# Cross-attention, then a top-8 mixture-of-experts layer with a shared expert

A Trainium2 kernel in raw Bass, and a series of changes to it. Each change is traced through the code, then its result is given.

The kernel works through tokens in chunks of 512, two per batch entry, with a `Fori` loop over `B - 1` entries and the last entry written out after it. Within a chunk each compute engine steps through `NE` experts; at fixed steps it also runs attention, layer norm and routing for the chunk that follows. TensorE multiplies in three passes over high and low halves of the operands, ScalarE makes the high halves and the exponentials and tanh, VectorE makes the low halves, softmax maxima and reciprocals, statistics and top-8, and Pool computes the inverse roots and scales each expert's hidden tile. All order between engines comes from semaphores; in the chunks `upto` derives their counts from the loop variable, with `FREE` = 2 added in advance where a two-slot buffer starts empty. The sync queue loads `x`, stages the weights and stores `x2`.

## The inputs

The reference program's inputs, by name, type and shape:

~~~text
x: float32 [4, 1024, 256]
ctx_1024: float32 [4, 154, 256]
mask_SxS2_bk0: bool [1024, 154]
L0_xattn_Wq: float32 [256, 256]
L0_xattn_bq: float32 [256]
L0_xattn_Wk: float32 [256, 256]
L0_xattn_bk: float32 [256]
L0_xattn_Wv: float32 [256, 256]
L0_xattn_bv: float32 [256]
L0_ffn_gate_w: float32 [16, 256]
L0_ffn_w_gate: float32 [16, 256, 128]
L0_ffn_w_up: float32 [16, 256, 128]
L0_ffn_w_down: float32 [16, 128, 256]
L0_ffn_sw_gate: float32 [256, 128]
L0_ffn_sw_up: float32 [256, 128]
L0_ffn_sw_down: float32 [128, 256]
~~~

## The kernel

This version passes the check below. Parts that the changes do not touch are left out, as marked.

~~~python
from contextlib import ExitStack
import concourse.bass as bass
from concourse import mybir
ALU = mybir.AluOpType
ACT = mybir.ActivationFunctionType
AX_X = mybir.AxisListType.X
F32 = mybir.dt.float32
F32R = mybir.dt.float32r
U32 = mybir.dt.uint32
U8 = mybir.dt.uint8
P = 128
LN_EPS = 1e-5
NORM_EPS = 1e-12
MASKED = -3e38
HI, LO = 0, 1
def xattn_moe_kernel(nc, x, ctx, mask, Wq, bq, Wk, bk, Wv, bv, gate_w, w_gate, w_up, w_down,
                     sw_gate, sw_up, sw_down, out):
    B, S, D = x.shape
    KEYS = ctx.shape[1]
    E, _, H = w_gate.shape
    TOK = 512
    TILES = TOK // P
    CHUNKS = B * S // TOK
    KD = D // P
    NE = E + 1
    TAIL = KEYS - P
    STACK = 96
    CKEYS = B * KEYS
    CT = -(-CKEYS // P)
    HALF = CKEYS // 2
    WCOLS = 2 * KD * H + D
    UP0, DN0 = KD * H, 2 * KD * H
    SCALE = float(D) ** -0.5
# ... lines 34 to 38 left out
    with ExitStack() as stack:
        def sb(name, shape, dt=F32):
            return stack.enter_context(nc.sbuf_tensor(name, shape, dt))
        def sem(name):
            return stack.enter_context(nc.semaphore(name))
        W = sb("W", [P, NE, 2, WCOLS], F32R)
        A = sb("A", [P, B, 2, KD, KEYS], F32R)
        Brow = sb("Brow", [2, CKEYS], F32R)
        V = sb("V", [P, B, 2, D], F32R)
        Vtail = sb("Vtail", [STACK, B, D], F32R)
        G = sb("G", [P, KD, 2 * E], F32R)
        keep = sb("keep", [P, S // P, KEYS])
        ident = sb("ident", [P, P])
        ones2 = sb("ones2", [2, P], F32R)
# ... lines 53 to 74 left out
        STAGES = 3
# ... lines 76 to 84 left out
        KT = hidden_flat[:, KD * CKEYS:2 * KD * CKEYS].rearrange("p (k c) -> p k c", k=KD)
# ... lines 86 to 98 left out
        def bank(name):
            return stack.enter_context(nc.psum_tensor(name, [P, 512], F32))
        gate_ps = [bank(f"gate_ps{i}") for i in range(2)]
        up_ps = [bank(f"up_ps{i}") for i in range(2)]
        y_ps = [bank(f"y_ps{i}") for i in range(2)]
        f_ps = [bank(f"f_ps{i}") for i in range(2)]
        ctx_loaded, w_in_loaded, small_loaded, mask_loaded, x_loaded, stored, crow_loaded = (
            sem(n) for n in ("ctx_loaded", "w_in_loaded", "small_loaded", "mask_loaded", "x_loaded", "stored",
                             "crow_loaded"))
        staged = [sem(f"staged{i}") for i in range(STAGES)]
        (consts_set, ctx_turned, ctxT_read, wq_turned, wqT_read, kt_made, kt_read, a_made, a_hi, a_lo, brow_made,
         brow_scaled, brow_split, v_made, v_hi, v_lo, gate_summed, gate_inv, gate_scaled, gate_turned, gate_split,
         keep_set, pads_set, w_hi, w_lo) = (
            sem(n) for n in ("consts_set", "ctx_turned", "ctxT_read", "wq_turned", "wqT_read", "kt_made", "kt_read",
                             "a_made", "a_hi", "a_lo", "brow_made", "brow_scaled", "brow_split", "v_made", "v_hi", "v_lo",
                             "gate_summed", "gate_inv", "gate_scaled", "gate_turned", "gate_split", "keep_set",
                             "pads_set", "w_hi", "w_lo"))
        (ln1_stats, ln1_rstd, ln1_done, t1_turned, t1_hi, t1_lo, scored, maxed, exped, rsummed, p_turned, p_hi, p_lo,
         attended, x2_made, ln2_stats, ln2_rstd, inv_norms, ln2_done, t2_turned, t2_hi, t2_lo, routed_z, z_summed,
         tanh_z, scores_set, topped, rest_set, picked, combined, c_turned, c_read, bn_step, pool_step) = (
            sem(n) for n in ("ln1_stats", "ln1_rstd", "ln1_done", "t1_turned", "t1_hi", "t1_lo", "scored", "maxed",
                             "exped", "rsummed", "p_turned", "p_hi", "p_lo", "attended", "x2_made", "ln2_stats",
                             "ln2_rstd", "inv_norms", "ln2_done", "t2_turned", "t2_hi", "t2_lo", "routed_z",
                             "z_summed", "tanh_z", "scores_set", "topped", "rest_set", "picked", "combined",
                             "c_turned", "c_read", "bn_step", "pool_step"))
        (gate_done, up_done, tanh_done, silu_done, prod_done, c_spread, h_done, h_hi, h_lo, down_done, y_read,
         y_turned, y_added) = (
            sem(n) for n in ("gate_done", "up_done", "tanh_done", "silu_done", "prod_done", "c_spread", "h_done",
                             "h_hi", "h_lo", "down_done", "y_read", "y_turned", "y_added"))
        FREE = 2
        def upto(b, hf, per, k):
            return b * (2 * per) + (per * hf + k)
        def first_chunk(b, hf):
            return isinstance(b, int) and b == 0 and hf == 0
        def wait_apart(eng, *waits):
            counts = [n if isinstance(n, int) else eng.to_reg(n) for _, n in waits]
            eng.wait_ge(consts_set, 1)
            for (what, _), n in zip(waits, counts):
                if not isinstance(n, int) or n > 0:
                    eng.wait_ge(what, n)
        def slot(hf, e):
            return (NE * hf + e) % 2
        def nxt(hf, e):
            return (hf, e) if e < NE else (hf + 1, e - NE)
        block = stack.enter_context(nc.Block())
        @block.sync
        def _(sp):
            sp.sem_inc(stored, 16 * FREE)
            sp.dma_start(ctx_in[:, 0:CT - 1, :], ctx_rows[0:(CT - 1) * P, :].rearrange("(t p) d -> p t d", p=P)) \
                .then_inc(ctx_loaded, 16)
            sp.dma_start(ctx_in[0:CKEYS - (CT - 1) * P, CT - 1, :], ctx_rows[(CT - 1) * P:CKEYS, :]) \
                .then_inc(ctx_loaded, 16)
            sp.dma_start(xin[:], x_rows[0]).then_inc(x_loaded, 16)
            for t, w in ((wk_in[:], Wk), (wq_in, Wq), (wv_in, Wv)):
                sp.dma_start(t, w.rearrange("(k p) e -> p k e", p=P)).then_inc(w_in_loaded, 16)
            sp.dma_start(bk_col[:], bk.rearrange("(k p) -> p k", p=P), allow_slow_non_contiguous=True) \
                .then_inc(small_loaded, 16)
            sp.dma_start(bq_col[:], bq.rearrange("(k p) -> p k", p=P), allow_slow_non_contiguous=True) \
                .then_inc(small_loaded, 16)
            sp.dma_start(bv_row[:], bv.rearrange("(a d) -> a d", a=1)).then_inc(small_loaded, 16)
            sp.dma_start(gw_in[:], gate_w).then_inc(small_loaded, 16)
            sp.dma_start(mask_in[:], mask.rearrange("(t p) k -> p t k", p=P)).then_inc(mask_loaded, 16)
            for e in range(NE):
                if e >= STAGES:
                    sp.wait_ge(w_hi, e - STAGES + 1)
                    sp.wait_ge(w_lo, e - STAGES + 1)
                g, u, d = (sw_gate, sw_up, sw_down) if e == 0 else (w_gate[e - 1], w_up[e - 1], w_down[e - 1])
                s = stage[:, e % STAGES, :]
                sp.dma_start(s[:, 0:UP0].rearrange("p (k h) -> p k h", k=KD), g.rearrange("(k p) h -> p k h", p=P)) \
                    .then_inc(staged[e % STAGES], 16)
                sp.dma_start(s[:, UP0:DN0].rearrange("p (k h) -> p k h", k=KD), u.rearrange("(k p) h -> p k h", p=P)) \
                    .then_inc(staged[e % STAGES], 16)
                sp.dma_start(s[:, DN0:WCOLS], d).then_inc(staged[e % STAGES], 16)
            sp.wait_ge(x2_made, 2)
            sp.dma_start(xin[:], x_rows[1]).then_inc(x_loaded, 16)
            def chunk(b, hf, load):
                if load:
                    sp.wait_ge(x2_made, upto(b, hf, 2, 4))
                    sp.dma_start(xin[:], x_rows[b * 2 + (hf + 2)]).then_inc(x_loaded, 16)
                sp.wait_ge(y_added, upto(b, hf, 2, 2 + FREE))
                sp.dma_start(out_rows[b * 2 + hf], x2[:, hf]).then_inc(stored, 16)
            with sp.Fori(0, B - 1) as b:
                chunk(b, 0, True)
                chunk(b, 1, True)
            chunk(B - 1, 0, False)
            chunk(B - 1, 1, False)
            sp.wait_ge(stored, 16 * (CHUNKS + FREE))
        @block.tensor
        def _(pe):
            mm = nc.tensor.matmul
            def three_pass(ps, pairs, first, last):
                for i, ((lh, ll), (rh, rl)) in enumerate(pairs):
                    mm(ps, lh, rh, start=first and i == 0, stop=False)
                    mm(ps, lh, rl, start=False, stop=False)
                    ins = mm(ps, ll, rh, start=False, stop=last and i == len(pairs) - 1)
                return ins
            def setup():
                pe.wait_ge(consts_set, 1)
                pe.wait_ge(ctx_loaded, 32)
                for k in range(KD):
                    for t in range(CT):
                        n = min(P, CKEYS - t * P)
                        to = gate_ps[k][:, t * P:t * P + n] if t < 4 else up_ps[k][:, 0:n]
                        ins = nc.tensor.transpose(to, ctx_in[0:n, t, k * P:(k + 1) * P], ident[0:n, 0:n])
                    ins.then_inc(ctx_turned, 1)
                pe.wait_ge(w_in_loaded, 48)
                for m in range(KD):
# ... lines 206 to 210 left out
                for m in range(KD):
                    for n in range(2):
                        to = (y_ps if m == 0 else gate_ps)[n][:, 0:HALF]
                        for k in range(KD):
                            ins = mm(to, wk_in[:, k, m * P:(m + 1) * P], ctxT[:, k, n * HALF:(n + 1) * HALF],
# ... lines 216 to 219 left out
                for k in range(KD):
                    for n in range(2):
                        to = (up_ps if k == 0 else f_ps)[n][:, 0:HALF]
                        for m in range(KD):
                            ins = mm(to, wqT[:, m, k * P:(k + 1) * P], KT[:, m, n * HALF:(n + 1) * HALF],
# ... lines 225 to 234 left out
                for bb in range(B):
# ... lines 236 to 238 left out
                    for t, (r0, n) in enumerate(((0, P), (P, TAIL))):
                        to = (gate_ps if bb % 2 == 0 else up_ps)[t][0:n, 0:D]
                        for k in range(KD):
                            mm(to, ctxT[:, k, bb * KEYS + r0:bb * KEYS + r0 + n], wv_in[:, k, :], start=k == 0,
# ... lines 243 to 251 left out
            def turn_ln(ready, turned, b, hf):
                pe.wait_ge(ready, upto(b, hf, 1, 1))
                for k in range(KD):
                    for j in range(TILES):
                        ins = nc.tensor.transpose(f_ps[k][:, j * P:(j + 1) * P], xn[:, j, k * P:(k + 1) * P], ident[:])
                    ins.then_inc(turned, 1)
            def turn_x(b, hf):
                if not first_chunk(b, hf):
                    pe.wait_ge(y_added, upto(b, hf - 1, 2, FREE))
                turn_ln(ln1_done, t1_turned, b, hf)
# ... lines 262 to 274 left out
            def turn_p(b, hf):
                pe.wait_ge(exped, upto(b, hf, TILES, TILES))
                for q, (c0, n) in enumerate(((0, P), (P, TAIL))):
                    for j in range(TILES):
                        ins = nc.tensor.transpose(f_ps[q][0:n, j * P:(j + 1) * P], att[:, j, c0:c0 + n], ident[:])
                    ins.then_inc(p_turned, 1)
            def attend(b, hf):
                pe.wait_ge(p_hi, upto(b, hf, 3, 3))
                pe.wait_ge(p_lo, upto(b, hf, 2, 2))
                par, bi = hf % 2, b + hf // 2
                for j in range(TILES):
                    to = f_ps[j // 2][:, (j % 2) * D:(j % 2 + 1) * D]
                    c = slice(j * P, (j + 1) * P)
                    three_pass(to, [((xT[:, par, HI, 0, c], xT[:, par, LO, 0, c]), (V[:, bi, HI, :], V[:, bi, LO, :]))],
                               first=True, last=False)
                    ins = mm(to, ptail[:, c], Vtail[:, bi, :], start=False, stop=True)
                    if j % 2:
                        ins.then_inc(attended, 1)
            def logits(b, hf):
                pe.wait_ge(t2_hi, upto(b, hf, 2, 2))
                pe.wait_ge(t2_lo, upto(b, hf, 2, 2))
                par = hf % 2
                for j in range(TILES):
                    o, c = j * 2 * E, slice(j * P, (j + 1) * P)
                    for k in range(KD):
                        mm(f_ps[0][:, o:o + 2 * E], xT[:, par, HI, k, c], G[:, k, :], start=k == 0, stop=False)
                    for k in range(KD):
                        ins = mm(f_ps[0][:, o:o + E], xT[:, par, LO, k, c], G[:, k, 0:E], start=False,
                                 stop=k == KD - 1)
                ins.then_inc(routed_z, 1)
            def turn_c(b, hf):
                pe.wait_ge(combined, upto(b, hf, 1, 1))
                for j in range(TILES):
                    ins = nc.tensor.transpose(f_ps[1][0:E, j * P:(j + 1) * P], cw[:, j, :], ident[:])
                ins.then_inc(c_turned, 1)
# ... lines 310 to 325 left out
            def down(b, hf, e):
                i = slot(hf, e)
                pe.wait_ge(h_hi, upto(b, hf, NE, e + 1 + FREE))
                pe.wait_ge(h_lo, upto(b, hf, NE, e + 1 + FREE))
                if e == 0:
                    pe.wait_ge(y_read, upto(b, hf, 2, FREE))
                for m in range(KD):
                    col = DN0 + m * P
                    ins = three_pass(y_ps[m][:], [((W[:, e, HI, col:col + P], W[:, e, LO, col:col + P]),
                                                   (hs[:, i, HI, :], hs[:, i, LO, :]))],
                                     first=e == 0, last=e == NE - 1)
                ins.then_inc(down_done, 1)
            def turn_y(b, hf, front):
                pe.wait_ge(y_read, upto(b, hf, 2, 2 + FREE))
                if front:
                    pe.wait_ge(c_read, upto(b, hf, 1, 2))
                else:
                    pe.wait_ge(y_added, upto(b, hf, 2, FREE))
                for j in range(TILES):
# ... lines 345 to 349 left out
            def chunk(b, hf, front, last):
                for s in range(NE):
                    down(b, hf, s)
                    if s + 3 < NE or not last:
                        gate_up(b, hf, s + 3)
                    if front:
                        if s == 1:
                            turn_x(b, hf + 1)
                        if s == 3:
                            scores(b, hf + 1)
                        if s == 6:
                            turn_p(b, hf + 1)
                        if s == 8:
                            attend(b, hf + 1)
                        if s == 11:
                            turn_ln(ln2_done, t2_turned, b, hf + 1)
                        if s == 13:
                            logits(b, hf + 1)
                        if s == 15:
                            turn_c(b, hf + 1)
                turn_y(b, hf, front)
            pe.sem_inc(down_done, FREE)
            pe.sem_inc(y_turned, FREE)
            setup()
            turn_x(0, 0)
# ... lines 375 to 391 left out
        def _(act):
            af = nc.scalar.activation
            def setup():
# ... lines 395 to 399 left out
                for m in range(KD):
                    for n in range(2):
                        act.wait_ge(kt_made, 2 * m + n + 1)
                        af(KT[:, m, n * HALF:(n + 1) * HALF], (y_ps if m == 0 else gate_ps)[n][:, 0:HALF],
                           ACT.Identity, bias=bk_col[:, m:m + 1]).then_inc(kt_read, 1)
                for k in range(KD):
                    for n in range(2):
                        act.wait_ge(a_made, 2 * k + n + 1)
                        af(A[:, 2 * n:2 * n + 2, HI, k, :],
                           (up_ps if k == 0 else f_ps)[n][:, 0:HALF].rearrange("p (b q) -> p b q", b=2),
                           ACT.Copy, scale=SCALE).then_inc(a_hi, 1)
                for n in range(2):
# ... lines 412 to 417 left out
                for bb in range(B):
                    act.wait_ge(v_made, bb + 1)
                    ps = gate_ps if bb % 2 == 0 else up_ps
                    af(V[:, bb, HI, :], ps[0][:, 0:D], ACT.Copy).then_inc(v_hi, 1)
                    af(Vtail[0:TAIL, bb, :], ps[1][0:TAIL, 0:D], ACT.Copy).then_inc(v_hi, 1)
# ... lines 423 to 427 left out
            def split_w(e):
                act.wait_ge(staged[e % STAGES], 48 * (e // STAGES + 1))
                af(W[:, e, HI, :], stage[:, e % STAGES, :], ACT.Copy).then_inc(w_hi, 1)
            def turned_hi(turned, done, b, hf):
                for k in range(KD):
                    act.wait_ge(turned, upto(b, hf, 2, k + 1))
                    af(xT[:, hf % 2, HI, k, :], f_ps[k][:], ACT.Copy).then_inc(done, 1)
            def exps(b, hf):
                for j in range(TILES):
                    act.wait_ge(maxed, upto(b, hf, 2, j // 2 + 1))
                    af(att[:, j, :], att[:, j, :], ACT.Exp, bias=nmax[:, j:j + 1], accum_out=esum[:, j:j + 1]) \
                        .then_inc(exped, 1)
            def probs_hi(b, hf):
                act.wait_ge(p_turned, upto(b, hf, 2, 1))
                af(xT[:, hf % 2, HI, 0, :], f_ps[0][:], ACT.Copy).then_inc(p_hi, 1)
                act.wait_ge(p_turned, upto(b, hf, 2, 2))
                af(ptail[0:TAIL, :], f_ps[1][0:TAIL, :], ACT.Copy).then_inc(p_hi, 1)
                af(ptail[64:64 + TAIL, :], f_ps[1][0:TAIL, :], ACT.Copy).then_inc(p_hi, 1)
            def tanh_scores(b, hf):
                act.wait_ge(z_summed, upto(b, hf, 1, 1))
                act.wait_ge(inv_norms, upto(b, hf, 1, 1))
                for j in range(TILES):
                    ins = af(z[:, j, :], z[:, j, :], ACT.Tanh, scale=inorm[:, j:j + 1])
                ins.then_inc(tanh_z, 1)
            def combine_rows(b, hf):
                act.wait_ge(c_turned, upto(b, hf, 1, 1))
                if not first_chunk(b, hf):
                    act.wait_ge(crow_loaded, upto(b, hf, 64, 0))
                af(cT[0:E, :], f_ps[1][0:E, :], ACT.Copy).then_inc(c_read, 1)
                act.wait_ge(c_read, upto(b, hf, 1, 1))
                if not first_chunk(b, hf):
                    act.wait_ge(c_spread, upto(b, hf, E, 0))
                for g in range(4):
                    act.dma_start(crow[32 * g:32 * g + 1, :, :], cT[4 * g:4 * g + 4, :]).then_inc(crow_loaded, 16)
            def tanh_gate(b, hf, e):
                hf, e = nxt(hf, e)
                i = slot(hf, e)
                act.wait_ge(gate_done, upto(b, hf, NE, e + 1))
                act.wait_ge(h_done, upto(b, hf, NE, e - 1 + FREE))
                af(ew[:, i, :], gate_ps[i][:], ACT.Tanh, scale=0.5).then_inc(tanh_done, 1)
            def hidden_hi(b, hf, e):
                hf, e = nxt(hf, e)
                i = slot(hf, e)
                act.wait_ge(h_done, upto(b, hf, NE, e + 1 + FREE))
                act.wait_ge(down_done, upto(b, hf, NE, e - 1 + FREE))
                af(hs[:, i, HI, :], h[:, i, :], ACT.Copy).then_inc(h_hi, 1)
            def read_y(b, hf):
                act.wait_ge(down_done, upto(b, hf, NE, NE + FREE))
                act.wait_ge(y_turned, upto(b, hf, 2, FREE))
                for m in range(KD):
                    af(ysb[:, m, :], y_ps[m][:], ACT.Copy).then_inc(y_read, 1)
            def chunk(b, hf, front, last):
                for s in range(NE):
                    if s + 2 < NE or not last:
                        tanh_gate(b, hf, s + 2)
                    if s + 1 < NE or not last:
                        hidden_hi(b, hf, s + 1)
                    if front:
                        if s == 2:
                            turned_hi(t1_turned, t1_hi, b, hf + 1)
                        if s == 4:
                            exps(b, hf + 1)
                        if s == 7:
                            probs_hi(b, hf + 1)
                        if s == 12:
                            turned_hi(t2_turned, t2_hi, b, hf + 1)
                        if s == 14:
                            tanh_scores(b, hf + 1)
                        if s == 16:
                            combine_rows(b, hf + 1)
                read_y(b, hf)
            act.sem_inc(h_hi, FREE)
            act.sem_inc(y_read, FREE)
            setup()
            turned_hi(t1_turned, t1_hi, 0, 0)
# ... lines 503 to 518 left out
        def _(dve):
            V_ = nc.vector
            def setup():
                dve.wait_ge(small_loaded, 64)
                for i in range(2):
                    ins = V_.tensor_copy(bq2[:, :, i], bq_col[:])
                ins.then_inc(consts_set, 1)
                V_.memset(ptail[:].bitcast(U32), 0)
                V_.memset(Vtail[:].bitcast(U32), 0).then_inc(pads_set, 1)
                for m in range(KD):
                    dve.wait_ge(wq_turned, m + 1)
                    V_.tensor_copy(wqT[:, m, :], f_ps[m][:, 0:D]).then_inc(wqT_read, 1)
                for k in range(KD):
                    for n in range(2):
                        dve.wait_ge(a_hi, 2 * k + n + 1)
                        V_.scalar_tensor_tensor(
                            out=A[:, 2 * n:2 * n + 2, LO, k, :],
                            in0=(up_ps if k == 0 else f_ps)[n][:, 0:HALF].rearrange("p (b q) -> p b q", b=2),
                            scalar=SCALE, in1=A[:, 2 * n:2 * n + 2, HI, k, :].bitcast(F32),
                            op0=ALU.mult, op1=ALU.subtract).then_inc(a_lo, 1)
                dve.wait_ge(brow_scaled, 3)
                V_.scalar_tensor_tensor(out=Brow[:], in0=brow_hi[:].bitcast(F32), scalar=lo_row[:, 0:1],
                                        in1=brow_f[:], op0=ALU.mult, op1=ALU.add).then_inc(brow_split, 1)
                for bb in range(B):
                    dve.wait_ge(v_hi, 3 * bb + 3)
                    ps = gate_ps if bb % 2 == 0 else up_ps
                    V_.tensor_tensor(V[:, bb, LO, :], ps[0][:, 0:D], V[:, bb, HI, :].bitcast(F32), ALU.subtract) \
                        .then_inc(v_lo, 1)
                    V_.tensor_tensor(Vtail[64:64 + TAIL, bb, :], ps[1][0:TAIL, 0:D],
                                     Vtail[0:TAIL, bb, :].bitcast(F32), ALU.subtract).then_inc(v_lo, 1)
                dve.wait_ge(gate_inv, 1)
                V_.tensor_scalar(gw_n[:], gw_in[:], gsq[:, 2:3], None, ALU.mult).then_inc(gate_scaled, 1)
                dve.wait_ge(gate_split, 1)
                V_.tensor_tensor(G[:, :, E:2 * E], y_ps[0][:, 0:KD * E].rearrange("p (k e) -> p k e", k=KD),
                                 G[:, :, 0:E].bitcast(F32), ALU.subtract).then_inc(gate_split, 1)
                dve.wait_ge(mask_loaded, 16)
                dve.wait_ge(consts_set, 2)
                V_.memset(zero_keys, 0.0).then_inc(keep_set, 1)
                V_.memset(keep[:], MASKED).then_inc(keep_set, 1)
                dve.wait_ge(keep_set, 2)
                for t in range(S // P):
                    ins = V_.copy_predicated(keep[:, t, :], mask_in[:, t, :], zero_keys)
                ins.then_inc(keep_set, 1)
                dve.wait_ge(keep_set, 3)
            def split_w(e):
                dve.wait_ge(w_hi, e + 1)
                V_.tensor_tensor(W[:, e, LO, :], stage[:, e % STAGES, :], W[:, e, HI, :].bitcast(F32),
                                 ALU.subtract).then_inc(w_lo, 1)
            def ln_stats(src, done, b, hf, first):
                for j in range(TILES):
                    ins = V_.bn_stats(stats[:, j, :], src[:, j, :])
                ins.then_inc(bn_step, 1)
                wait_apart(dve, (bn_step, upto(b, hf, 2, 1 if first else 2)))
                for j in range(TILES):
                    ins = V_.bn_aggr(meanvar[:, j, :], stats[:, j, :])
                ins.then_inc(done, 1)
            def ln_scale(src, rstd_ready, done, b, hf):
                dve.wait_ge(rstd_ready, upto(b, hf, 1, 1))
                for j in range(TILES):
                    ins = V_.tensor_scalar(xn[:, j, :], src[:, j, :], meanvar[:, j, 0:1], rstd[:, j:j + 1],
                                           ALU.subtract, ALU.mult)
                ins.then_inc(done, 1)
            def ln1_stats_(b, hf):
                dve.wait_ge(x_loaded, upto(b, hf, 16, 16))
                ln_stats(xin, ln1_stats, b, hf, True)
            def ln1_scale_(b, hf):
                if not first_chunk(b, hf):
                    dve.wait_ge(t2_turned, upto(b, hf, 2, 0))
                ln_scale(xin, ln1_rstd, ln1_done, b, hf)
            def turned_lo(hi_done, done, b, hf):
                for k in range(KD):
                    dve.wait_ge(hi_done, upto(b, hf, 2, k + 1))
                    V_.tensor_tensor(xT[:, hf % 2, LO, k, :], f_ps[k][:], xT[:, hf % 2, HI, k, :].bitcast(F32),
                                     ALU.subtract).then_inc(done, 1)
            def mask_and_max(b, hf):
                for q in range(2):
                    wait_apart(dve, (scored, upto(b, hf, 2, q + 1)))
                    for j in (2 * q, 2 * q + 1):
                        ins = V_.tensor_tensor_reduce(att[:, j, :], f_ps[q][:, (j % 2) * D:(j % 2) * D + KEYS],
                                                      keep[:, (hf % 2) * TILES + j, :], 1.0, MASKED, ALU.add,
                                                      ALU.max, rsum[:, j:j + 1])
                    ins.then_inc(maxes, 1)
                    dve.wait_ge(maxes, upto(b, hf, 2, q + 1))
                    V_.tensor_scalar(nmax[:, 2 * q:2 * q + 2], rsum[:, 2 * q:2 * q + 2], -1.0, None, ALU.mult) \
                        .then_inc(maxed, 1)
            def sum_reciprocal(b, hf):
                dve.wait_ge(exped, upto(b, hf, TILES, TILES))
                dve.wait_ge(maxed, upto(b, hf, 2, 2))
                V_.reciprocal(rsum, esum).then_inc(rsummed, 1)
            def probs_lo(b, hf):
                dve.wait_ge(p_hi, upto(b, hf, 3, 1))
                V_.tensor_tensor(xT[:, hf % 2, LO, 0, :], f_ps[0][:], xT[:, hf % 2, HI, 0, :].bitcast(F32),
                                 ALU.subtract).then_inc(p_lo, 1)
                dve.wait_ge(p_hi, upto(b, hf, 3, 3))
                V_.tensor_tensor(ptail[32:32 + TAIL, :], f_ps[1][0:TAIL, :], ptail[0:TAIL, :].bitcast(F32),
                                 ALU.subtract).then_inc(p_lo, 1)
            def residual(b, hf):
                dve.wait_ge(rsummed, upto(b, hf, 1, 1))
                dve.wait_ge(stored, upto(b, hf, 16, 16))
                for q in range(2):
                    dve.wait_ge(attended, upto(b, hf, 2, q + 1))
                    for j in (2 * q, 2 * q + 1):
                        ins = V_.scalar_tensor_tensor(out=x2[:, hf % 2, j, :],
                                                      in0=f_ps[q][:, (j % 2) * D:(j % 2 + 1) * D],
                                                      scalar=rsum[:, j:j + 1], in1=xin[:, j, :],
                                                      op0=ALU.mult, op1=ALU.add)
                    ins.then_inc(x2_made, 1)
            def ln2_stats_(b, hf):
                dve.wait_ge(x2_made, upto(b, hf, 2, 2))
                ln_stats(x2[:, hf % 2], ln2_stats, b, hf, False)
            def ln2_scale_(b, hf):
                ln_scale(x2[:, hf % 2], ln2_rstd, ln2_done, b, hf)
            def sum_logits(b, hf):
                dve.wait_ge(routed_z, upto(b, hf, 1, 1))
                V_.tensor_reduce(z, f_ps[0][:, 0:TILES * 2 * E].rearrange("p (j t e) -> p j e t", j=TILES, t=2),
                                 AX_X, ALU.add).then_inc(z_summed, 1)
            def top_experts(b, hf):
                dve.wait_ge(tanh_z, upto(b, hf, 1, 1))
                V_.tensor_scalar(score, z, 0.5, 0.5, ALU.mult, ALU.add).then_inc(scores_set, 1)
                wait_apart(dve, (scores_set, upto(b, hf, 1, 1)))
                for j in range(TILES):
                    ins = V_.max(top8[:, j, :], score[:, j, :])
                ins.then_inc(topped, 1)
                wait_apart(dve, (topped, upto(b, hf, 1, 1)))
                for j in range(TILES):
                    V_.match_replace(rest[:, j, :], top8[:, j, :], score[:, j, :], 0.0).then_inc(rest_set, 1)
                V_.tensor_reduce(ssum, top8[:], AX_X, ALU.add).then_inc(rest_set, 1)
                dve.wait_ge(rest_set, upto(b, hf, TILES + 1, TILES + 1))
                V_.tensor_tensor(cw, score, rest, ALU.subtract).then_inc(picked, 1)
                V_.reciprocal(srec, ssum).then_inc(picked, 1)
                dve.wait_ge(picked, upto(b, hf, 2, 2))
                for j in range(TILES):
                    ins = V_.tensor_scalar(cw[:, j, :], cw[:, j, :], srec[:, j:j + 1], 0.5, ALU.mult, ALU.mult)
                ins.then_inc(combined, 1)
            def silu_up(b, hf, e):
                hf, e = nxt(hf, e)
                i = slot(hf, e)
                dve.wait_ge(tanh_done, upto(b, hf, NE, e + 1))
                V_.scalar_tensor_tensor(out=ew[:, i, :], in0=ew[:, i, :], scalar=1.0, in1=gate_ps[i][:],
                                        op0=ALU.add, op1=ALU.mult).then_inc(silu_done, 1)
                dve.wait_ge(silu_done, upto(b, hf, NE, e + 1 + FREE))
                dve.wait_ge(up_done, upto(b, hf, NE, e + 1))
                V_.tensor_tensor(ew[:, i, :], ew[:, i, :], up_ps[i][:], ALU.mult).then_inc(prod_done, 1)
            def hidden_lo(b, hf, e):
                hf, e = nxt(hf, e)
                i = slot(hf, e)
                dve.wait_ge(h_hi, upto(b, hf, NE, e + 1 + FREE))
                V_.tensor_tensor(hs[:, i, LO, :], h[:, i, :], hs[:, i, HI, :].bitcast(F32), ALU.subtract) \
                    .then_inc(h_lo, 1)
            def add_y(b, hf):
                for q in range(2):
                    dve.wait_ge(y_turned, upto(b, hf, 2, q + 1 + FREE))
                    v = x2[:, hf, 2 * q:2 * q + 2, :].rearrange("p j d -> p (j d)")
                    V_.tensor_tensor(v, v, f_ps[q][:], ALU.add).then_inc(y_added, 1)
            def chunk(b, hf, front, last):
                for s in range(NE):
                    if s + 2 < NE or not last:
                        silu_up(b, hf, s + 2)
                    if s + 1 < NE or not last:
                        hidden_lo(b, hf, s + 1)
                    if front:
                        if s == 0:
                            ln1_stats_(b, hf + 1)
                        if s == 1:
                            ln1_scale_(b, hf + 1)
                        if s == 2:
                            turned_lo(t1_hi, t1_lo, b, hf + 1)
                        if s == 4:
                            mask_and_max(b, hf + 1)
                        if s == 5:
                            sum_reciprocal(b, hf + 1)
                        if s == 7:
                            probs_lo(b, hf + 1)
                        if s == 9:
                            residual(b, hf + 1)
                            ln2_stats_(b, hf + 1)
                        if s == 10:
                            ln2_scale_(b, hf + 1)
                        if s == 12:
                            turned_lo(t2_hi, t2_lo, b, hf + 1)
                        if s == 14:
                            sum_logits(b, hf + 1)
                        if s == 15:
                            top_experts(b, hf + 1)
                add_y(b, hf)
            maxes = sem("maxes")
            for s_ in (silu_done, prod_done, h_lo):
                dve.sem_inc(s_, FREE)
            dve.sem_inc(y_added, FREE)
            ln1_stats_(0, 0)
            ln1_scale_(0, 0)
# ... lines 710 to 731 left out
        def _(pool):
            pg = nc.gpsimd
            steps = [0]
            def setup():
                pg.memset(ident[:], 0.0).then_inc(pool_step, 1)
                pg.memset(lo_row[:], -1.0).then_inc(pool_step, 1)
                pg.memset(minus_half[:], -0.5)
                pg.memset(ones1[:], 1.0).then_inc(pool_step, 1)
                pool.wait_ge(pool_step, 3)
                pg.tensor_copy(ones2[:], ones1[:])
                pg.memset(lo_row[0:1, :], 0.0)
                pg.affine_select(out=ident[:], in_=ident[:], compare_op=ALU.not_equal, fill=1.0, base=0,
                                 pattern=[[-1, P]], channel_multiplier=1).then_inc(consts_set, 1)
            def gate_norm():
                pool.wait_ge(gate_summed, 1)
                pg.tensor_scalar(gsq[:, 1:2], gsq[:, 0:1], 1.0, NORM_EPS ** 2, ALU.mult, ALU.max) \
                    .then_inc(pool_step, 1)
                pool.wait_ge(pool_step, 4)
                pg.tensor_tensor(gsq[:, 2:3], gsq[:, 1:2], minus_half[0:E, 0:1], ALU.pow).then_inc(gate_inv, 1)
            def inverse_std(stats_ready, done, b, hf, spreads):
                waits = [(stats_ready, upto(b, hf, 1, 1))]
                if spreads:
                    waits.append((c_spread, upto(b, hf - 1, E, spreads)))
                wait_apart(pool, *waits)
                pg.tensor_scalar(var_eps, meanvar[:, :, 1], LN_EPS, 1.0, ALU.add, ALU.mult).then_inc(std_step, 1)
                first = stats_ready is ln1_stats
                pool.wait_ge(std_step, upto(b, hf, 2, 1 if first else 2))
                pg.tensor_tensor(rstd, var_eps, minus_half[:], ALU.pow).then_inc(done, 1)
            def inverse_norm(b, hf, spreads):
                pool.wait_ge(ln2_rstd, upto(b, hf, 1, 1))
                if spreads:
                    pool.wait_ge(c_spread, upto(b, hf - 1, E, spreads))
                pg.tensor_tensor(rsq, rstd, rstd, ALU.mult).then_inc(norm_step, 1)
                pool.wait_ge(norm_step, upto(b, hf, 3, 1))
                pg.tensor_tensor(nsq, rsq, meanvar[:, :, 1], ALU.mult).then_inc(norm_step, 1)
                wait_apart(pool, (norm_step, upto(b, hf, 3, 2)))
                pg.tensor_scalar(nsq, nsq, 4.0 * D, 4.0 * NORM_EPS ** 2, ALU.mult, ALU.max).then_inc(norm_step, 1)
                pool.wait_ge(norm_step, upto(b, hf, 3, 3))
                pg.tensor_tensor(inorm, nsq, minus_half[:], ALU.pow).then_inc(inv_norms, 1)
            def spread(b, hf, e):
                hf, e = nxt(hf, e)
                if e == 0:
                    return
                wait_apart(pool, (h_done, upto(b, hf, NE, e + FREE)), (crow_loaded, upto(b, hf, 64, 64)))
                r = e - 1
                pg.partition_broadcast(cb[:, e % 2, :], crow[32 * (r // 4):32 * (r // 4) + 1, r % 4, :]) \
                    .then_inc(c_spread, 1)
            def weighted(b, hf, e):
                hf, e = nxt(hf, e)
                i = slot(hf, e)
                if e == 0:
                    wait_apart(pool, (prod_done, upto(b, hf, NE, 1 + FREE)), (h_hi, upto(b, hf, NE, FREE - 1)),
                               (h_lo, upto(b, hf, NE, FREE - 1)))
                    pg.tensor_scalar(h[:, i, :], ew[:, i, :], 0.5, 1.0, ALU.mult, ALU.mult).then_inc(h_done, 1)
                else:
                    pool.wait_ge(prod_done, upto(b, hf, NE, e + 1 + FREE))
                    pool.wait_ge(h_hi, upto(b, hf, NE, e - 1 + FREE))
                    pool.wait_ge(h_lo, upto(b, hf, NE, e - 1 + FREE))
                    pool.wait_ge(c_spread, upto(b, hf, E, e))
                    pg.tensor_tensor(h[:, i, :], ew[:, i, :], cb[:, e % 2, :], ALU.mult).then_inc(h_done, 1)
            def chunk(b, hf, front, last):
                for s in range(NE):
                    if s + 1 < NE or not last:
                        weighted(b, hf, s + 1)
                    if s + 2 < NE or not last:
                        spread(b, hf, s + 2)
                    if front:
                        if s == 0:
                            inverse_std(ln1_stats, ln1_rstd, b, hf + 1, 2)
                        if s == 9:
                            inverse_std(ln2_stats, ln2_rstd, b, hf + 1, 11)
                        if s == 10:
                            inverse_norm(b, hf + 1, 12)
            std_step, norm_step = sem("std_step"), sem("norm_step")
            pool.sem_inc(h_done, FREE)
            setup()
            inverse_std(ln1_stats, ln1_rstd, 0, 0, 0)
            gate_norm()
            inverse_std(ln2_stats, ln2_rstd, 0, 0, 0)
            inverse_norm(0, 0, 0)
            weighted(0, 0, 0)
            spread(0, 0, 1)
            with pool.Fori(0, B - 1) as b:
                chunk(b, 0, True, False)
                chunk(b, 1, True, False)
            chunk(B - 1, 0, True, False)
            chunk(B - 1, 1, False, True)
_INS = ['x', 'ctx_1024', 'mask_SxS2_bk0', 'L0_xattn_Wq', 'L0_xattn_bq', 'L0_xattn_Wk', 'L0_xattn_bk',
        'L0_xattn_Wv', 'L0_xattn_bv', 'L0_ffn_gate_w', 'L0_ffn_w_gate', 'L0_ffn_w_up', 'L0_ffn_w_down',
        'L0_ffn_sw_gate', 'L0_ffn_sw_up', 'L0_ffn_sw_down']
def kernel(**inputs):
    import numpy as _np
    import concourse.bacc as _bacc
    from concourse.bass_utils import run_bass_kernel_spmd as _run
    nc = _bacc.Bacc("TRN2", target_bir_lowering=False, num_devices=1, dynamic_dma_scratch_size=1024)
    arrays, args = {}, []
    for name in _INS:
        a = _np.ascontiguousarray(inputs[name])
        arrays[f"in_{name}_dram"] = a
        args.append(nc.dram_tensor(f"in_{name}_dram", a.shape, mybir.dt.from_np(a.dtype), kind="ExternalInput").ap())
    out = nc.dram_tensor("out_0_dram", arrays["in_x_dram"].shape, F32, kind="ExternalOutput").ap()
    xattn_moe_kernel(nc, *args, out)
    r = _run(nc, [arrays], core_ids=[0])
    return r.results[0]["out_0_dram"]
~~~

## The check

Each version is built for the chip and then run in the instruction-level simulator with its race detector on. The run must end, and the outputs must be finite and agree with the reference within bounds. A version can fail by a data race (a PSUM bank conflict among them), a semaphore race, a deadlock, NaN or inf, wrong values, a read of memory that it has not written, or a refusal by the build. The simulator fills memory that was never written with NaN and refuses most reads of bytes that still belong to an earlier tile.

## Change 1, to the kernel above

~~~diff
--- before.py
+++ after.py
@@ -169,6 +169,7 @@
                 sp.dma_start(s[:, UP0:DN0].rearrange("p (k h) -> p k h", k=KD), u.rearrange("(k p) h -> p k h", p=P)) \
                     .then_inc(staged[e % STAGES], 16)
                 sp.dma_start(s[:, DN0:WCOLS], d).then_inc(staged[e % STAGES], 16)
+            sp.sem_inc(stored, 16 * FREE)
             sp.wait_ge(x2_made, 2)
             sp.dma_start(xin[:], x_rows[1]).then_inc(x_loaded, 16)
             def chunk(b, hf, load):
@@ -554,7 +555,7 @@
                 dve.wait_ge(mask_loaded, 16)
                 dve.wait_ge(consts_set, 2)
                 V_.memset(zero_keys, 0.0).then_inc(keep_set, 1)
-                V_.memset(keep[:], MASKED).then_inc(keep_set, 1)
+                V_.memset(keep[:], float("-inf")).then_inc(keep_set, 1)
                 dve.wait_ge(keep_set, 2)
                 for t in range(S // P):
                     ins = V_.copy_predicated(keep[:, t, :], mask_in[:, t, :], zero_keys)
~~~

The change adds a second `sp.sem_inc(stored, 16 * FREE)` after the weight loads, and fills `keep` with negative infinity instead of `MASKED`. Two things are to be checked: whether each wait on `stored`, in `residual` and at the end of the sync block, is met only once the stores it stands for have landed, and whether `mask_and_max` and `exps` yield finite results from the values in `keep`.

`stored` starts at `16 * FREE` = 32, and each landed store adds 16. `residual` for chunk c, counted over both halves, waits for 16c + 16. From 32 that takes c - 1 stores, the last being chunk c - 2, which read the half `x2[:, hf % 2]` now written. The second `sp.sem_inc(stored, 16 * FREE)` raises the start to 64, so c - 3 stores suffice, and the closing wait on `16 * (CHUNKS + FREE)` is met with two stores still out. Chunks 0 and 1 need no store, so this race on `x2` opens only at chunk 2.

`setup` fills all of `keep` with negative infinity. `V_.copy_predicated(keep[:, t, :], mask_in[:, t, :], zero_keys)` then writes zeros only where the mask is set, so every masked key stays infinite. `mask_and_max` adds `keep` to the logits for chunk 0 already, ahead of chunk 2's `residual`, so the infinity is met first.

On a chip a row with one open key would survive, since `Exp` gives 0 for -Inf (the Trainium skill, "ScalarE: Activation LUTs"). The check, however, fails a version by inf, and `keep` holds it.

Verdict: it produces NaN or inf.

Result: the version produced NaN or inf.

~~~text
NonfiniteError: keep has 15104 nonfinite elements, 76.62337662337663%
~~~

## Change 2, to the kernel above

~~~diff
--- before.py
+++ after.py
@@ -764,7 +764,7 @@
                 pg.tensor_tensor(rsq, rstd, rstd, ALU.mult).then_inc(norm_step, 1)
                 pool.wait_ge(norm_step, upto(b, hf, 3, 1))
                 pg.tensor_tensor(nsq, rsq, meanvar[:, :, 1], ALU.mult).then_inc(norm_step, 1)
-                wait_apart(pool, (norm_step, upto(b, hf, 3, 2)))
+                pool.wait_ge(norm_step, upto(b, hf, 3, 2))
                 pg.tensor_scalar(nsq, nsq, 4.0 * D, 4.0 * NORM_EPS ** 2, ALU.mult, ALU.max).then_inc(norm_step, 1)
                 pool.wait_ge(norm_step, upto(b, hf, 3, 3))
                 pg.tensor_tensor(inorm, nsq, minus_half[:], ALU.pow).then_inc(inv_norms, 1)
@@ -772,7 +772,9 @@
                 hf, e = nxt(hf, e)
                 if e == 0:
                     return
-                wait_apart(pool, (h_done, upto(b, hf, NE, e + FREE)), (crow_loaded, upto(b, hf, 64, 64)))
+                if e == 1:
+                    pool.wait_ge(crow_loaded, upto(b, hf, 64, 64))
+                pool.wait_ge(h_done, upto(b, hf, NE, e - 1 + FREE))
                 r = e - 1
                 pg.partition_broadcast(cb[:, e % 2, :], crow[32 * (r // 4):32 * (r // 4) + 1, r % 4, :]) \
                     .then_inc(c_spread, 1)
~~~

The change gives `inverse_norm` a plain wait on `norm_step`, and makes `spread` wait on `crow_loaded` only for `e == 1` and on `h_done` for one count less. Two things are to be checked: whether `h_done` at `e - 1 + FREE` means the last reader of `cb[:, e % 2, :]` has finished, and whether the single `crow_loaded` wait covers every read of `crow` in the chunk.

`weighted` raises `h_done` once per expert above `FREE` = 2, so expert k brings the chunk's count to k + 1 + FREE. `spread` for expert e now waits for e - 1 + FREE, which expert e - 2 reaches. From expert 3 on, that expert was the last reader of `cb[:, e % 2, :]`; for experts 1 and 2 the last reader came before it. So the slot is free. The `crow_loaded` wait at `e == 1` covers all four loads, and `combine_rows` reloads `crow` only once `c_spread` shows the previous chunk's spreads done. As data, both places hold.

In `chunk`, `weighted(b, hf, s + 1)` stands directly before `spread(b, hf, s + 2)`. At s = 3 these are expert 4's product and expert 5's broadcast. The broadcast waits for count 6, reached by expert 3, so expert 4's `pg.tensor_tensor` may still be running, with Q7 core 2 reading partitions 32-47. A core starts the next Pool instruction once its own share is done (the Trainium skill, "GPSIMD Engine Reference").

Here r = 4, so the broadcast fetches `crow` from partition 32; experts 1 to 4 used partition 0. By the same page's table of extended reach, core 0 as well as core 2 can reach partitions 32-47. With core 0 doing the fetch, two cores read partitions 32-47 with nothing serialising them, which can corrupt data on the chip.

Verdict: it fails with a data race.

Result: the version failed with a data race.

~~~text
RaceCondition: Serialization hazard (Pool instruction with Q7 core 2 reading SBUF partitions 32-47 then Pool instruction with Q7 core 0 reading SBUF partitions 32-47): the earlier instruction is Pool instruction #41 and engine Pool is only synchronized with Pool instructions through #39 when the current instruction issues; two Q7 cores both reading, or both writing, the same 16 SBUF partitions at the same time can corrupt data and hang the Pool engine (seen on trn2 hardware). Make the Pool engine wait for the earlier instruction's completion before it issues the current one.
Earlier instruction:
[cut]
~~~

## Change 3, to the kernel above

~~~diff
--- before.py
+++ after.py
@@ -635,11 +635,11 @@
             def top_experts(b, hf):
                 dve.wait_ge(tanh_z, upto(b, hf, 1, 1))
                 V_.tensor_scalar(score, z, 0.5, 0.5, ALU.mult, ALU.add).then_inc(scores_set, 1)
-                wait_apart(dve, (scores_set, upto(b, hf, 1, 1)))
+                dve.wait_ge(scores_set, upto(b, hf, 1, 1))
                 for j in range(TILES):
                     ins = V_.max(top8[:, j, :], score[:, j, :])
                 ins.then_inc(topped, 1)
-                wait_apart(dve, (topped, upto(b, hf, 1, 1)))
+                dve.wait_ge(topped, upto(b, hf, 1, 1))
                 for j in range(TILES):
                     V_.match_replace(rest[:, j, :], top8[:, j, :], score[:, j, :], 0.0).then_inc(rest_set, 1)
                 V_.tensor_reduce(ssum, top8[:], AX_X, ALU.add).then_inc(rest_set, 1)
~~~

The change replaces the two `wait_apart` calls in `top_experts` with direct `dve.wait_ge` calls on the same semaphores and counts. Two things are to be checked: whether the waits on `scores_set` and `topped` still hold `V_.max` and `match_replace` until `score` and `top8` are written in every iteration, and whether anything there depends on the `consts_set` wait that `wait_apart` places between count and wait.

`V_.tensor_scalar(score, z, 0.5, 0.5, ALU.mult, ALU.add)` raises `scores_set` once per chunk. The wait asks for `upto(b, hf, 1, 1)` = 2b + hf + 1, the number of calls including this one; at hf = 2 that is 2(b + 1) + 1, the next entry's first chunk. Only this chunk's `score` meets it. `topped` has the same count and rides on the fourth `V_.max`. The first three results are written by VectorE operations ahead of it in the same queue, so the wait on `topped` covers them too. Each increment belongs to an instruction ahead of its wait, so no circle forms. The line `dve.wait_ge(tanh_z, upto(b, hf, 1, 1))` already hands the same expression to a direct wait.

`consts_set` is raised by Pool's `affine_select` on `ident` and by the copy into `bq2`. `top_experts` reads `z`, `score`, `top8`, `rest`, `ssum`, `srec`, `cw` and immediates, so neither constant. Its counts are never below 1, so the `n > 0` test in `wait_apart` dropped nothing. Both waits keep their force.

Verdict: it passes the check.

Result: the version passed the check.
